# A change to a kernel

A Trainium2 kernel in raw Bass. Each change is traced through the code before it is run; then its result is given, and at the end why.

## The inputs

From the reference program:

~~~python
kernel_name = 'mk_recurrent_d1_jaxref_r4_f577cb'
_drawn_inputs = setup_inputs
def setup_inputs(seed: int=0):
    np.random.seed(seed)
    _w = jnp.asarray
    def _L0_attn_setup():
        import jax, jax.numpy as jnp
        import numpy as np
        NUM_HEADS = 16
        key = jax.random.key(seed)
        ks = jax.random.split(key, 5)
        B, S, H = (2, 512, 256)
        scale = 0.02
        return {'x': jax.random.normal(ks[0], (B, S, H), dtype=jnp.float32), 'w_qkv': jax.random.normal(ks[1], (H, 3 * H), dtype=jnp.float32) * scale, 'b_qkv': jax.random.normal(ks[2], (3 * H,), dtype=jnp.float32) * scale, 'w_out': jax.random.normal(ks[3], (H, H), dtype=jnp.float32) * scale, 'b_out': jax.random.normal(ks[4], (H,), dtype=jnp.float32) * scale}
    _L0_attn_in = _L0_attn_setup()
    def _L0_ffn_setup():
        import jax, jax.numpy as jnp
        import numpy as np
        import math
        D_IN = 256
        FEATURES = (1024, 1024, 256)
        BATCH, SEQ = (8, 512)
        def _conn_dense(kernel_bool, x):
            w = jnp.where(kernel_bool, jnp.float32(1.0), jnp.float32(-1.0))
            return x @ w
        key = jax.random.key(seed)
        kx, kk0, kk1, kk2 = jax.random.split(key, 4)
        x = jax.random.normal(kx, (BATCH, SEQ, D_IN), dtype=jnp.float32)
        k0 = jax.random.randint(kk0, (2 * D_IN, FEATURES[0]), 0, 2).astype(jnp.bool_)
        k1 = jax.random.randint(kk1, (FEATURES[0], FEATURES[1]), 0, 2).astype(jnp.bool_)
        k2 = jax.random.randint(kk2, (FEATURES[1], FEATURES[2]), 0, 2).astype(jnp.bool_)
        s0 = jnp.asarray(1.0 / math.sqrt(2 * D_IN), dtype=jnp.float32)
        s1 = jnp.asarray(1.0 / math.sqrt(FEATURES[0]), dtype=jnp.float32)
        s2 = jnp.asarray(1.0 / math.sqrt(FEATURES[1]), dtype=jnp.float32)
        return {'x': x, 'k0': k0, 'k1': k1, 'k2': k2, 's0': s0, 's1': s1, 's2': s2}
    _L0_ffn_in = _L0_ffn_setup()
    _d = {'L0_attn_x': _L0_attn_in['x'], 'L0_attn_w_qkv': _L0_attn_in['w_qkv'], 'L0_attn_b_qkv': _L0_attn_in['b_qkv'], 'L0_attn_w_out': _L0_attn_in['w_out'], 'L0_attn_b_out': _L0_attn_in['b_out'], 'L0_ffn_k0': _L0_ffn_in['k0'], 'L0_ffn_k1': _L0_ffn_in['k1'], 'L0_ffn_k2': _L0_ffn_in['k2'], 'L0_ffn_s0': _L0_ffn_in['s0'], 'L0_ffn_s1': _L0_ffn_in['s1'], 'L0_ffn_s2': _L0_ffn_in['s2']}
    _x0 = _d['L0_attn_x']
    _d['L0_attn_x'] = jax.random.normal(jax.random.fold_in(jax.random.key(seed), 1), (4, 2048, 256), dtype=_x0.dtype)
    del _x0
    return _d
def setup_inputs(seed=0):
    import zlib
    import numpy as np
    out = dict(_drawn_inputs(seed))
    spreads = {}
    factors = {'L0_attn_w_qkv': 6.412,
     'L0_attn_b_qkv': 6.394,
     'L0_attn_w_out': 4.859,
     'L0_attn_b_out': 5.461}
    for name, (base, spread) in spreads.items():
        noise = np.random.default_rng([zlib.crc32(name.encode()), seed]).standard_normal(out[name].shape)
        drawn = base * np.exp(spread * noise) if base else spread * noise
        out[name] = jnp.asarray(drawn.astype(out[name].dtype))
    for name, factor in factors.items():
        out[name] = (out[name] * factor).astype(out[name].dtype)
    return out
~~~

## The kernel

This version passes the check below. Parts that the changes do not touch are left out, as marked.

~~~python
from contextlib import ExitStack
import numpy as np
import concourse.bass as bass
from concourse import mybir
F32 = mybir.dt.float32
F32R = mybir.dt.float32r
BF16 = mybir.dt.bfloat16
U8 = mybir.dt.uint8
ALU = mybir.AluOpType
ACT = mybir.ActivationFunctionType
AX_X = mybir.AxisListType.X
P = 128
B, S, H = 4, 2048, 256
HEADS, HD = 16, 16
EPS = 1e-5
F0 = 1024
CHUNK = 512
TT = CHUNK // P
NCHUNK = B * S // CHUNK
CPB = S // CHUNK
KH = H // P
KF = F0 // P
GH = 4
NG = HEADS // GH
GROUPS = B * NG
SPLIT = 3
VW = 32
DMA = 16
Q_PARTS = (0, 0, 1, 1, 0, 2)
K_PARTS = (0, 1, 0, 1, 2, 0)
DEPTH = HD * len(Q_PARTS)
DEPTH_MAX = DEPTH + SPLIT
class Scratch:
    def __init__(self, nc):
        self.qk = nc.dram_tensor("qk_parts", [2, SPLIT, B, H, S], BF16, kind="Internal").ap()
        self.v = nc.dram_tensor("v_padded", [B, NG, CPB, P, TT * GH * VW], F32, kind="Internal").ap()
        self.gate = nc.dram_tensor("gate", [KH, P, B * S], F32, kind="Internal").ap()
        self.o = nc.dram_tensor("heads_out", [NCHUNK, P, TT, H], F32, kind="Internal").ap()
def build_identity(pool, identity, done):
    pool.memset(identity[:], 0.0).then_inc(done, 1)
    pool.wait_ge(done, 1)
    pool.affine_select(out=identity[:], in_=identity[:], pattern=[[-1, P]], compare_op=ALU.not_equal,
                       fill=1.0, base=0, channel_multiplier=1).then_inc(done, 1)
def project_and_gate(nc, x, w_qkv, b_qkv, k0, k1, k2, s0, s1, s2, scratch):
    L0, QK, V, L1, L2 = 0, KF, KF + 2 * KH, KF + 2 * KH + TT, 2 * KF + 2 * KH + TT
    PER = L2 + KH
    BANKS = 6
    by_act = [QK <= p < V or p >= L2 for p in range(PER)]
    ACT_PER, DVE_PER = sum(by_act), PER - sum(by_act)
    def freed_in_chunk(p):
        return sum(by_act[q] == by_act[p] for q in range(p + 1))
    LN_STEPS = 4
    with ExitStack() as ctx:
        def sb(name, shape, dt=F32):
            return ctx.enter_context(nc.sbuf_tensor("a_" + name, shape, dt))
        def sem(name):
            return ctx.enter_context(nc.semaphore("a_" + name))
        identity = sb("identity", [P, P])
        wqkv = sb("wqkv", [P, KH, 3 * H])
        bqk = sb("bqk", [P, 2 * KH])
        bv = sb("bv", [P, H])
        scales = sb("scales", [P, 3])
        sign2 = sb("sign2", [P, 4])
        negsign1 = sb("negsign1", [P, 1])
        gate_scale = sb("gate_scale", [P, 3])
        k0s = sb("k0s", [P, 2, KH, F0], U8)
        k1s = sb("k1s", [P, KF, F0], U8)
        k2s = sb("k2s", [P, KF, H], U8)
        w0d = sb("w0d", [P, KH, F0], BF16)
        w0 = sb("w0", [P, KH, F0], F32R)
        w1 = sb("w1", [P, KF, F0], F32R)
        w2 = sb("w2", [P, KF, H], F32R)
        xs = sb("xs", [P, TT, H])
        xn = sb("xn", [P, TT, H])
        stats = sb("stats", [P, TT, 6])
        mean_var = sb("mean_var", [P, TT, 2])
        var = sb("var", [P, TT])
        std = sb("std", [P, TT])
        inv = sb("inv", [P, TT])
        newton = sb("newton", [P, TT])
        rstd = sb("rstd", [P, TT])
        xT = sb("xT", [P, KH, CHUNK])
        xT_hi = sb("xT_hi", [P, KH, CHUNK], F32R)
        xT_lo = sb("xT_lo", [P, KH, CHUNK], F32R)
        u0_hi = sb("u0_hi", [P, KF, CHUNK], F32R)
        u0_lo = sb("u0_lo", [P, KF, CHUNK], F32R)
        u1_hi = sb("u1_hi", [P, KF, CHUNK], F32R)
        u1_lo = sb("u1_lo", [P, KF, CHUNK], F32R)
        qkf = sb("qkf", [P, 2 * KH, CHUNK])
        qk_parts = sb("qk_parts", [P, 2 * KH, SPLIT, CHUNK], BF16)
        v_pad = sb("v_pad", [P, TT, HEADS, VW])
        gT = sb("gT", [P, KH, CHUNK])
        acc = ctx.enter_context(nc.psum_tensor("a_acc", [P, BANKS, CHUNK], F32))
        turned = ctx.enter_context(nc.psum_tensor("a_turned", [P, KH, CHUNK], F32))
        id_done = sem("id_done")
        scales_loaded, biases_loaded = sem("scales_loaded"), sem("biases_loaded")
        wqkv_loaded = sem("wqkv_loaded")
        k0_loaded, k1_loaded, k2_loaded = sem("k0_loaded"), sem("k1_loaded"), sem("k2_loaded")
        signs = sem("signs")
        w0_diff = sem("w0_diff")
        w0_ready, w1_ready, w2_ready = sem("w0_ready"), sem("w1_ready"), sem("w2_ready")
        v_ones = sem("v_ones")
        x_loaded = sem("x_loaded")
        ln_step = sem("ln_step")
        waited = sem("waited")
        var_ready, std_ready = sem("var_ready"), sem("std_ready")
        rstd_ready = sem("rstd_ready")
        xn_ready = sem("xn_ready")
        turned_ready = sem("turned_ready")
        xT_ready = sem("xT_ready")
        x_split = sem("x_split")
        group_ready = sem("group_ready")
        hi_ready = sem("hi_ready")
        act_freed = sem("act_freed")
        dve_freed = sem("dve_freed")
        qk_step = sem("qk_step")
        qk_split = sem("qk_split")
        qk_stored, v_stored, g_stored = sem("qk_stored"), sem("v_stored"), sem("g_stored")
        QK_STORES, V_STORES = 2 * KH, NG
        block = ctx.enter_context(nc.Block())
        x_t = x.rearrange("b s h -> (b s) h")
        @block.sync
        def _(sp):
            def load_x(j):
                src = x_t[bass.ds(j * CHUNK, CHUNK), :].rearrange("(t p) h -> p t h", p=P)
                sp.dma_start(xs[:], src).then_inc(x_loaded, DMA)
            load_x(0)
            sp.dma_start(k0s[:], k0.rearrange("(a k p) f -> p (a k) f", a=2, p=P)
                         .rearrange("p (a k) f -> p a k f", a=2)).then_inc(k0_loaded, DMA)
            sp.dma_start(wqkv[:], w_qkv.rearrange("(k p) f -> p k f", p=P)).then_inc(wqkv_loaded, DMA)
            sp.dma_start(k1s[:], k1.rearrange("(k p) f -> p k f", p=P)).then_inc(k1_loaded, DMA)
            sp.dma_start(k2s[:], k2.rearrange("(k p) f -> p k f", p=P)).then_inc(k2_loaded, DMA)
            def chunk(i, last):
                b, c = i // CPB, i % CPB
                if not last:
                    sp.wait_ge(xn_ready, (i + 1) * TT)
                    load_x(i + 1)
                for k in range(2 * KH):
                    w, ft = k // KH, k % KH
                    sp.wait_ge(qk_split, i * 2 * KH + k + 1)
                    dst = scratch.qk[w, :, bass.ds(b, 1), ft * P:(ft + 1) * P, bass.ds(c * CHUNK, CHUNK)]
                    sp.dma_start(dst.rearrange("s o p n -> p (o s) n"), qk_parts[:, k]).then_inc(qk_stored, DMA)
                sp.wait_ge(dve_freed, (i + 1) * DVE_PER + freed_in_chunk(V + TT - 1))
                for g in range(NG):
                    dst = scratch.v[bass.ds(b, 1), g, bass.ds(c, 1)].rearrange("o c p (t n) -> p (o c t) n", t=TT)
                    sp.dma_start(dst, v_pad[:, :, g * GH:(g + 1) * GH, :].rearrange("p t h w -> p t (h w)")
                                 ).then_inc(v_stored, DMA)
                sp.wait_ge(act_freed, (i + 1) * ACT_PER + freed_in_chunk(PER - 1))
                sp.dma_start(scratch.gate[:, :, bass.ds(i * CHUNK, CHUNK)].rearrange("k p n -> p k n"),
                             gT[:]).then_inc(g_stored, DMA)
            with nc.sync.Fori(0, NCHUNK - 1) as i:
                chunk(i, False)
            chunk(NCHUNK - 1, True)
            sp.wait_ge(qk_stored, (NCHUNK + 1) * QK_STORES * DMA)
            sp.wait_ge(v_stored, (NCHUNK + 1) * V_STORES * DMA)
            sp.wait_ge(g_stored, (NCHUNK + 1) * DMA)
        @block.gpsimd
        def _(pool):
            build_identity(pool, identity, id_done)
            pool.memset(v_pad[:], 0.0).then_inc(v_ones, 1)
            pool.wait_ge(v_ones, 1)
            pool.memset(v_pad[:, :, :, HD:HD + 1], 1.0).then_inc(v_ones, 1)
            pool.wait_ge(k2_loaded, DMA)
            pool.tensor_scalar(w2[:], k2s[:], 2.0, -1.0, ALU.mult, ALU.add).then_inc(w2_ready, 1)
        @block.tensor
        def _(pe):
            def turn(j):
                pe.wait_ge(xn_ready, (j + 1) * TT)
                for ft in range(KH):
                    for t in range(TT):
                        mm = pe.transpose(turned[:, ft, t * P:(t + 1) * P], xn[:, t, ft * P:(ft + 1) * P], identity[:])
                    mm.then_inc(turned_ready, 1)
            def chunk(i, last):
                def bank_of(p):
                    before = max(q for q in range(p - PER, p) if (q % PER) % BANKS == p % BANKS)
                    q = before % PER
                    freed, per = (act_freed, ACT_PER) if by_act[q] else (dve_freed, DVE_PER)
                    pe.wait_ge(freed, (i + (before >= 0)) * per + freed_in_chunk(q))
                    return acc[:, p % BANKS, :]
                pe.wait_ge(x_split, (i + 1) * 2 * KH)
                pe.wait_ge(w0_ready, KH)
                for m in range(KF):
                    out = bank_of(L0 + m)
                    for k in range(KH):
                        for n, part in enumerate((xT_hi, xT_lo)):
                            mm = pe.matmul(out, w0[:, k, m * P:(m + 1) * P], part[:, k, :],
                                           start=(k == 0 and n == 0), stop=(k == KH - 1 and n == 1))
                    mm.then_inc(group_ready, 1)
# ... lines 189 to 202 left out
                for m in range(KF):
                    out = bank_of(L1 + m)
                    for k in range(KF):
                        for n, part in enumerate((u0_hi, u0_lo)):
                            mm = pe.matmul(out, w1[:, k, m * P:(m + 1) * P], part[:, k, :],
                                           start=(k == 0 and n == 0), stop=(k == KF - 1 and n == 1))
                    mm.then_inc(group_ready, 1)
# ... lines 210 to 212 left out
                for m in range(KH):
                    out = bank_of(L2 + m)
                    for k in range(KF):
                        if m == 0:
                            pe.wait_ge(dve_freed, (i + 1) * DVE_PER + freed_in_chunk(L1 + k))
                        for n, part in enumerate((u1_hi, u1_lo)):
                            mm = pe.matmul(out, w2[:, k, m * P:(m + 1) * P], part[:, k, :],
                                           start=(k == 0 and n == 0), stop=(k == KF - 1 and n == 1))
                    mm.then_inc(group_ready, 1)
# ... lines 222 to 227 left out
        def _(act):
# ... lines 229 to 234 left out
            act.sem_inc(act_freed, ACT_PER)
            act.sem_inc(qk_stored, QK_STORES * DMA)
            act.sem_inc(v_stored, V_STORES * DMA)
            act.sem_inc(g_stored, DMA)
            def std_of(j):
                act.wait_ge(var_ready, j + 1)
                act.activation(std[:], var[:], ACT.Sqrt).then_inc(std_ready, 1)
            def copy_turned(j):
                for ft in range(KH):
                    act.wait_ge(turned_ready, j * KH + ft + 1)
                    act.activation(xT[:, ft, :], turned[:, ft, :], ACT.Copy).then_inc(xT_ready, 1)
            def high_parts(i, first, u_hi):
                for m in range(KF):
                    act.wait_ge(group_ready, i * PER + first + m + 1)
                    act.activation(u_hi[:, m, :], acc[:, (first + m) % BANKS, :], ACT.Relu).then_inc(hi_ready, 1)
            def chunk(i, last):
                high_parts(i, L0, u0_hi)
                if not last:
                    std_of(i + 1)
                act.wait_ge(qk_stored, (i + 1) * QK_STORES * DMA)
                for m in range(2 * KH):
                    act.wait_ge(group_ready, i * PER + QK + m + 1)
                    src = acc[:, (QK + m) % BANKS, :]
                    act.activation(qkf[:, m, :], src, ACT.Identity, bias=bqk[:, m:m + 1])
                    act.activation(qk_parts[:, m, 0, :], src, ACT.Identity, bias=bqk[:, m:m + 1]).then_inc(act_freed, 1)
                high_parts(i, L1, u1_hi)
                if not last:
# ... lines 262 to 279 left out
        def _(dve):
# ... lines 281 to 306 left out
            def split_x(j):
                for ft in range(KH):
                    dve.wait_ge(xT_ready, j * KH + ft + 1)
                    dve.tensor_copy(xT_hi[:, ft, :], xT[:, ft, :]).then_inc(x_split, 1)
                    dve.wait_ge(x_split, j * 2 * KH + 2 * ft + 1)
                    dve.tensor_tensor(xT_lo[:, ft, :], xT[:, ft, :], xT_hi[:, ft, :].bitcast(F32),
                                      ALU.subtract).then_inc(x_split, 1)
            def low_parts(i, first, u_hi, u_lo, before):
                for m in range(KF):
                    dve.wait_ge(hi_ready, i * 2 * KF + before + m + 1)
                    dve.scalar_tensor_tensor(u_lo[:, m, :], acc[:, (first + m) % BANKS, :], 0.0,
                                             u_hi[:, m, :].bitcast(F32), ALU.max, ALU.subtract).then_inc(dve_freed, 1)
            def chunk(i, last):
# ... lines 320 to 322 left out
                for m in range(2 * KH):
                    dve.wait_ge(act_freed, (i + 1) * ACT_PER + freed_in_chunk(QK + m))
                    at = (i * 2 * KH + m) * 2
                    dve.tensor_tensor(qkf[:, m, :], qkf[:, m, :], qk_parts[:, m, 0, :], ALU.subtract).then_inc(qk_step, 1)
                    dve.wait_ge(qk_step, at + 1)
                    dve.tensor_copy(qk_parts[:, m, 1, :], qkf[:, m, :]).then_inc(qk_step, 1)
                    dve.wait_ge(qk_step, at + 2)
                    dve.tensor_tensor(qk_parts[:, m, 2, :], qkf[:, m, :], qk_parts[:, m, 1, :],
                                      ALU.subtract).then_inc(qk_split, 1)
                dve.wait_ge(v_stored, (i + 1) * V_STORES * DMA)
                for t in range(TT):
                    dve.wait_ge(group_ready, i * PER + V + t + 1)
                    dve.tensor_tensor(v_pad[:, t, :, 0:HD],
                                      acc[:, (V + t) % BANKS, 0:H].rearrange("p (h d) -> p h d", h=HEADS),
                                      bv[:].rearrange("p (h d) -> p h d", h=HEADS), ALU.add).then_inc(dve_freed, 1)
# ... lines 338 to 369 left out
KB = S // P
S_BANKS, M_PAIRS = 3, 2
BATCH = 1
P_SLOTS = 8
def main_steps():
    out = []
    for c in range(CPB):
        first = TT * c
        order = list(range(KB - 1, first + TT - 1, -1)) + [first + 3, first, first + 2, first + 1]
        for n, kb in enumerate(order):
            cols = min(CHUNK, (kb - first + 1) * P)
            out.append((c, kb, cols, n == 0, n == len(order) - 1))
    return out
def max_units():
    return [(h, ib, kc, max(ib * P, kc * CHUNK))
            for kc in range(CPB) for ib in range(TT * (kc + 1)) for h in range(0, GH, 2)]
def body_order():
    steps, units = main_steps(), max_units()
    batches = [range(s, s + BATCH) for s in range(0, len(steps), BATCH)]
    N = len(batches)
    ends = {n: steps[b[-1]][0] for n, b in enumerate(batches) if steps[b[-1]][4]}
    work = [(kc + 1) * CHUNK - k0 + 30 for _, _, kc, k0 in units]
    size = [sum(steps[s][2] + 200 for s in b) for b in batches]
    NEG = N - 8 // BATCH
    slots = [(NEG + 1 + j) % N for j in range(N)]
    upto, total = [], 0
    for j in slots:
        total += size[j]
        goal = total / sum(size) * sum(work)
        upto.append(next((u for u in range(len(units)) if sum(work[:u + 1]) > goal * 1.0001), len(units)))
    begin = dict(zip(slots, [0] + upto[:-1]))
    end = dict(zip(slots, upto))
    def scores(n, d):
        mine = list(range(begin[n], end[n]))
        later = 1 if d == 0 and n <= NEG else 2 if d == 0 else d + 1
        heads = [(s, h) for s in batches[n] for h in range(GH)]
        at = [1 + round(k * (len(heads) - 1) / max(1, len(mine) - 1)) for k in range(len(mine))]
        for j in range(len(heads) + 1):
            for k, u in enumerate(mine):
                if at[k] == j:
                    yield ("M", later, u)
            if j < len(heads):
                yield ("S", d, *heads[j])
    out = []
    for n in range(N):
        out += [("PV", 0, s) for s in batches[n]]
        if n in ends:
            out += [("load", 2, ends[n]), ("out", 0, ends[n])]
        m = n + 3
        out += scores(m % N, m // N)
        if m == NEG + 1:
            out.append(("negmax", 1))
        if n in ends:
            out.append(("turn", 0, ends[n]))
    return out
def with_chunk(order):
    out = []
    after = {2: "fetch", 8: "heads", 18: "project", 24: "back"}
    for e in order:
        out.append(e)
        if e[0] == "PV" and e[2] in after:
            out.append((after[e[2]], 0, -NG))
    return out
def with_last_chunks(order):
    out, todo = [("fetch", 0, -NG), ("fetch", 0, 1 - CPB)], {4: "heads", 7: "project", 10: "back"}
    chunk, since = -NG, 0
    for e in order:
        out.append(e)
        if e[0] == "PV":
            since += 1
            if since in todo:
                out.append((todo.pop(since), 0, chunk))
        if not todo:
            todo[-1] = None
            after = (1 - CPB if chunk == -NG else chunk + 1) + 1
            if after <= 0:
                out.append(("fetch", 0, after))
        if e[0] == "turn":
            chunk, since = e[2] - CPB + 1, 0
            todo = {1: "heads", 2: "project", 3: "back"}
    return out + [(what, 0, chunk) for what in todo.values()]
def attend_and_combine(nc, x, w_out, b_out, out, scratch):
    steps, units = main_steps(), max_units()
    STEPS, UNITS = len(steps), len(units)
    SCORES = STEPS * GH
    diagonal = [s for s, (c, kb, *_) in enumerate(steps) if kb < TT * (c + 1)]
    last_step = [max(s for s in range(STEPS) if steps[s][0] == c) for c in range(CPB)]
    LOADS = len(Q_PARTS) + len(K_PARTS)
    def in_pairs(order):
        return [e for e in order if e[0] in ("M", "negmax", "turn", "heads", "project", "back")]
    whole = body_order()
    lead = [("M", 0, u) for u in range(UNITS)] + [("negmax", 0)]
    ahead = [(what, d - 1, *arg) for what, d, *arg in whole
             if (what == "S" and d == 1) or (what == "M" and d == 2)]
    lead += ahead
    last_order = with_last_chunks([e for e in whole if e[1] == 0])
    bank = [u % S_BANKS for u in range(SCORES)]
    if SCORES % S_BANKS == 1:
        bank[-1] = 1
    twice = bank + bank
    before = [max(q for q in range(SCORES + u) if twice[q] == bank[u]) - SCORES for u in range(SCORES)]
    with ExitStack() as ctx:
        def sb(name, shape, dt=F32):
            return ctx.enter_context(nc.sbuf_tensor("b_" + name, shape, dt))
        def pb(name, shape):
            return ctx.enter_context(nc.psum_tensor("b_" + name, shape, F32))
        def sem(name):
            return ctx.enter_context(nc.semaphore("b_" + name))
        identity = sb("identity", [P, P])
        identity16 = sb("identity16", [P, P], BF16)
        mask = sb("mask", [P, P], BF16)
        qst = [sb(f"qst{n}", [P, GH, S], BF16) for n in range(2)]
        kst = [sb(f"kst{n}", [P, GH, S], BF16) for n in range(2)]
        vst = [sb(f"vst{n}", [P, KB, GH * VW]) for n in range(2)]
        probs = sb("probs", [P, P_SLOTS, GH, CHUNK])
        part_max = sb("part_max", [P, GH, KB, CPB])
        neg_max = sb("neg_max", [P, P])
        max_rest = sb("max_rest", [GH * KB, P])
        max_parts = sb("max_parts", [GH * KB, SPLIT, P], BF16)
        sums_T = sb("sums_T", [P, CHUNK])
        inv_sum = sb("inv_sum", [P, CPB, TT, GH])
        o_norm = sb("o_norm", [P, CPB, TT, GH, HD])
        wo = sb("wo", [P, KH, H])
        bo = sb("bo", [P, KH])
        heads = [sb(f"heads{n}", [P, TT, H]) for n in range(2)]
        gate = [sb(f"gate{n}", [P, KH, CHUNK]) for n in range(2)]
        xs = [sb(f"xs{n}", [P, TT, H]) for n in range(2)]
        heads_T = sb("heads_T", [P, KH, CHUNK])
        prod_T = sb("prod_T", [P, KH, CHUNK])
        ys = sb("ys", [P, TT, H])
        s_ps, pair_ps = pb("s_ps", [P, S_BANKS, CHUNK]), pb("pair_ps", [P, M_PAIRS, 2, CHUNK])
        pv_ps = pb("pv_ps", [P, CHUNK])
        consts = sem("consts")
        ones = sem("ones")
        padded = sem("padded")
        loaded = [[sem(f"loaded{n}_{c}") for c in range(CPB)] for n in range(2)]
        v_loaded = [sem(f"v_loaded{n}") for n in range(2)]
        s_ready = sem("s_ready")
        exp_done = sem("exp_done")
        waited = sem("waited")
        masked = sem("masked")
        pv_done = sem("pv_done")
        out_done = sem("out_done")
        pair_ready = sem("pair_ready")
        pair_read = sem("pair_read")
        neg_done = sem("neg_done")
        max_step = sem("max_step")
        max_split = sem("max_split")
        max_rows = sem("max_rows")
        inv_done = sem("inv_done")
        o_stored = [sem(f"o_stored{c}") for c in range(CPB)]
        weights = sem("weights")
        fetched = [sem(f"fetched{n}") for n in range(2)]
        FETCHES = 3
        OTHERS = (NG - 1) * GH * HD
        y_stored = sem("y_stored")
        block = ctx.enter_context(nc.Block())
        x_t, out_t = (a.rearrange("b s h -> (b s) h") for a in (x, out))
        def over_groups(engine, body):
            body(0, 0, lead, 0, 0)
            use = len(in_pairs(lead))
            for begin, end, order in ((0, NG, whole), (NG, GROUPS - 2, with_chunk(whole))):
                per = len(in_pairs(order))
                with engine.Fori(begin // 2, end // 2) as pair:
                    for par in range(2):
                        n = 2 * pair + par
                        body(n, par, order, (n - begin) * per + use, (use + par * per) % M_PAIRS)
                use += (end - begin) * per
            for n in range(GROUPS - 2, GROUPS):
                order = last_order
                if n < GROUPS - 1:
                    order = with_chunk([e for e in whole if n + e[1] < GROUPS])
                body(n, n % 2, order, use, use % M_PAIRS)
                use += len(in_pairs(order))
        def tokens_of(pair):
            return pair.rearrange("p k (t h) -> p (k t) h", h=H)
        @block.sync
        def _(sp):
            def load_chunk(n, par, c):
                b, g = n // NG, n % NG
                cols = slice(c * CHUNK, (c + 1) * CHUNK)
                for w, (stack, parts) in enumerate(((qst, Q_PARTS), (kst, K_PARTS))):
                    for r, part in enumerate(parts):
                        src = scratch.qk[w, part, bass.ds(b, 1), bass.ds(g * GH * HD, GH * HD), cols]
                        sp.dma_start(stack[par][r * HD:(r + 1) * HD, :, cols],
                                     src.rearrange("o (h d) n -> d (o h) n", d=HD)).then_inc(loaded[par][c], DMA)
            def load_v(n, par):
                b, g = n // NG, n % NG
                src = scratch.v[bass.ds(b, 1), bass.ds(g, 1)].rearrange("o q c p n -> p (o q c) n")
                sp.dma_start(vst[par][:].rearrange("p (c t) n -> p c (t n)", c=CPB), src).then_inc(v_loaded[par], DMA)
            def body(n, par, order, use, first):
                for what, d, *arg in order:
                    to = (par + d) % 2
                    if what == "negmax":
                        sp.wait_ge(max_split, n + d + 1)
                        for part in range(SPLIT):
                            row = DEPTH + part
                            sp.dma_start(qst[to][row:row + 1, :, :].rearrange("o h (i c) -> o (h i) c", c=P),
                                         max_parts[:, part, :]).then_inc(max_rows, DMA)
                        use = use + 1
                    elif what == "load":
                        c = arg[0]
                        sp.wait_ge(pv_done, (n + 1) * STEPS + last_step[c] + 1)
                        load_chunk(n + d, to, c)
                        if c == CPB - 1:
                            load_v(n + d, to)
                    elif what == "fetch":
                        i, to = n + arg[0], (par + arg[0]) % 2
                        sp.dma_start(gate[to][:], scratch.gate[:, :, bass.ds(i * CHUNK, CHUNK)].rearrange("k p n -> p k n")
                                     ).then_inc(fetched[to], DMA)
                        sp.dma_start(xs[to][:], tokens(x_t, i)).then_inc(fetched[to], DMA)
                        if arg[0] == -NG:
                            for c in range(CPB):
                                sp.wait_ge(o_stored[c], (n // NG * NG + 1) * DMA)
                            cols = H
                        else:
                            sp.wait_ge(o_stored[i % CPB], GROUPS * DMA)
                            cols = OTHERS
                        sp.dma_start(heads[to][:, :, 0:cols],
                                     scratch.o[bass.ds(i, 1), :, :, 0:cols].rearrange("o p t n -> p (o t) n")
                                     ).then_inc(fetched[to], DMA)
                    elif what in ("M", "heads", "project"):
                        use = use + 1
                    elif what == "back":
                        use = use + 1
                        sp.wait_ge(pair_read, use)
                        sp.dma_start(tokens(out_t, n + arg[0]), ys[:]).then_inc(y_stored, DMA)
                    elif what == "turn":
                        c = arg[0]
                        b, g = n // NG, n % NG
                        use = use + 1
                        if order is last_order:
                            continue
                        sp.wait_ge(pair_read, use)
                        dst = scratch.o[bass.ds(b * CPB + c, 1), :, :, bass.ds(g * GH * HD, GH * HD)]
                        sp.dma_start(dst.rearrange("o p t n -> p (o t) n"),
                                     o_norm[:, c].rearrange("p t h d -> p t (h d)")).then_inc(o_stored[c], DMA)
            def tokens(a, i):
                return a[bass.ds(i * CHUNK, CHUNK), :].rearrange("(t p) h -> p t h", p=P)
            for n in range(2):
                for c in range(CPB):
# ... lines 611 to 620 left out
        def _(pool):
# ... lines 622 to 629 left out
            for n in range(2):
                pool.memset(kst[n][DEPTH:DEPTH_MAX, :, :], 1.0).then_inc(ones, 1)
                pool.wait_ge(ones, n + 1)
            with nc.gpsimd.Fori(0, GROUPS) as n:
                for s in diagonal:
                    cols = steps[s][2]
                    pool.wait_ge(exp_done, n * SCORES + (s + 1) * GH)
                    pool.sem_inc(waited, 1)
                    at = probs[:, s % P_SLOTS, :, cols - P:cols]
                    pool.affine_select(out=at, in_=at, pattern=[[0, GH], [-1, P]], compare_op=ALU.is_ge,
                                       fill=0.0, base=0, channel_multiplier=1).then_inc(masked, 1)
        @block.tensor
        def _(pe):
            pe.wait_ge(consts, 5)
            pe.wait_ge(padded, 1)
            def body(n, par, order, use, first):
                uses = 0
                def next_pair():
                    nonlocal uses
                    if order is not lead or uses >= M_PAIRS:
                        pe.wait_ge(pair_read, use + uses - M_PAIRS + 1)
                    uses += 1
                    return pair_ps[:, (first + uses - 1) % M_PAIRS]
                for what, d, *arg in order:
                    g, to = n + d, (par + d) % 2
                    if what == "S":
                        s, h = arg
                        c, kb, cols, _, _ = steps[s]
                        u = s * GH + h
                        if u == 0:
                            if order is lead:
                                pe.wait_ge(ones, 2)
                            pe.wait_ge(max_rows, (g + 1) * SPLIT * DMA)
                        if order is not lead or before[u] >= 0:
                            pe.wait_ge(exp_done, g * SCORES + before[u] + 1)
                        pe.matmul(s_ps[:, bank[u], 0:cols], kst[to][0:DEPTH_MAX, h, kb * P:(kb + 1) * P],
                                  qst[to][0:DEPTH_MAX, h, c * CHUNK:c * CHUNK + cols],
                                  start=True, stop=True).then_inc(s_ready, 1)
                    elif what == "M":
                        u = arg[0]
                        h0, ib, kc, k0 = units[u]
                        if u == 0 or units[u - 1][2] != kc:
                            pe.wait_ge(loaded[to][kc], (g // 2 + 1) * LOADS * DMA)
                        out = next_pair()[:, :, 0:(kc + 1) * CHUNK - k0]
                        on_diagonal = ib >= TT * kc
# ... lines 675 to 678 left out
                        for j in range(2):
                            mm = pe.matmul(out[:, j], qst[to][0:DEPTH, h0 + j, ib * P:(ib + 1) * P],
                                           kst[to][0:DEPTH, h0 + j, k0:(kc + 1) * CHUNK],
                                           start=not on_diagonal, stop=True, skip_group_check=on_diagonal)
                        mm.then_inc(pair_ready, 1)
# ... lines 684 to 687 left out
                    elif what == "PV":
                        s = arg[0]
                        c, kb, cols, start, stop = steps[s]
                        if s == 0:
                            pe.wait_ge(v_loaded[par], (n // 2 + 1) * DMA)
                        pe.wait_ge(exp_done, n * SCORES + (s + 1) * GH)
                        if s in diagonal:
                            pe.wait_ge(masked, n * len(diagonal) + diagonal.index(s) + 1)
                        if start:
                            pe.wait_ge(out_done, n * CPB + c + 1)
                        for h in range(GH):
                            mm = pe.matmul(pv_ps[h * VW:(h + 1) * VW, 0:cols], vst[par][:, kb, h * VW:(h + 1) * VW],
                                           probs[:, s % P_SLOTS, h, 0:cols], start=start, stop=stop)
                        mm.then_inc(pv_done, 1)
                    elif what == "heads":
                        out = next_pair()
                        to = (par + arg[0]) % 2
                        pe.wait_ge(fetched[to], ((n + arg[0]) // 2 + 1) * FETCHES * DMA)
                        if arg[0] != -NG:
                            pe.wait_ge(pair_read, use + turned)
                        for ft in range(KH):
                            for t in range(TT):
                                mm = pe.transpose(out[:, ft, t * P:(t + 1) * P], heads[to][:, t, ft * P:(ft + 1) * P],
                                                  identity[:])
                        mm.then_inc(pair_ready, 1)
# ... lines 713 to 723 left out
                    elif what == "back":
                        out = next_pair()
                        pe.wait_ge(pair_read, use + combining)
                        for t in range(TT):
                            for ft in range(KH):
                                mm = pe.transpose(tokens_of(out)[:, t, ft * P:(ft + 1) * P],
                                                  prod_T[:, ft, t * P:(t + 1) * P], identity[:])
                        mm.then_inc(pair_ready, 1)
                    elif what == "turn":
# ... lines 733 to 740 left out
        def _(act):
# ... lines 742 to 745 left out
            act.sem_inc(y_stored, DMA)
            def body(n, par, order, use, first):
                for what, d, *arg in order:
                    g = n + d
                    if what == "S":
                        s, h = arg
                        cols = steps[s][2]
                        u = s * GH + h
                        if h == 0:
                            act.wait_ge(pv_done, (g + 1) * STEPS + s - P_SLOTS + 1)
                        act.wait_ge(s_ready, g * SCORES + u + 1)
                        act.activation(probs[:, s % P_SLOTS, h, 0:cols], s_ps[:, bank[u], 0:cols], ACT.Exp,
                                       scale=HD ** -0.5).then_inc(exp_done, 1)
                    elif what == "out":
                        act.wait_ge(pv_done, (n + 1) * STEPS + last_step[arg[0]] + 1)
# ... lines 761 to 763 left out
        def _(dve):
            dve.memset(neg_max[:, GH * KB:], 0.0).then_inc(padded, 1)
            def body(n, par, order, use, first):
                uses = 0
                def next_pair():
                    nonlocal uses
                    dve.wait_ge(pair_ready, use + uses + 1)
                    uses += 1
                    return pair_ps[:, (first + uses - 1) % M_PAIRS]
                for what, d, *arg in order:
                    g = n + d
# ... lines 775 to 778 left out
                    elif what == "negmax":
                        rows = neg_max[:, 0:GH * KB].rearrange("p (h i) -> p h i", h=GH)
                        dve.wait_ge(pair_read, use + uses)
                        for c in range(CPB):
                            blocks = slice(c * TT, (c + 1) * TT)
                            last = dve.tensor_reduce(rows[:, :, blocks], part_max[:, :, blocks, c:CPB], AX_X, ALU.max,
                                                     negate=True)
                        last.then_inc(neg_done, 1)
                        src = next_pair()[0:GH * KB, 0, 0:P]
                        dve.tensor_copy(max_parts[:, 0, :], src).then_inc(max_step, 1)
                        dve.wait_ge(max_step, 2 * g + 1)
                        dve.tensor_tensor(max_rest[:], src, max_parts[:, 0, :], ALU.subtract).then_inc(pair_read, 1)
                        dve.wait_ge(pair_read, use + uses)
                        dve.tensor_copy(max_parts[:, 1, :], max_rest[:]).then_inc(max_step, 1)
# ... lines 793 to 797 left out
                    elif what == "project":
                        src = next_pair()
                        dve.wait_ge(weights, 2 * DMA)
                        to = (par + arg[0]) % 2
                        dve.wait_ge(fetched[to], ((n + arg[0]) // 2 + 1) * FETCHES * DMA)
                        for m in range(KH):
                            last = dve.scalar_tensor_tensor(prod_T[:, m, :], src[:, m], bo[:, m:m + 1], gate[to][:, m, :],
                                                            ALU.add, ALU.mult)
                        last.then_inc(pair_read, 1)
                    elif what == "back":
                        src = next_pair()
                        dve.wait_ge(y_stored, (n + arg[0] + 1) * DMA)
                        dve.tensor_tensor(ys[:], tokens_of(src), xs[(par + arg[0]) % 2][:], ALU.add).then_inc(pair_read, 1)
                    elif what == "turn":
                        c = arg[0]
# ... lines 813 to 815 left out
                        else:
                            dve.wait_ge(o_stored[c], (n + 1) * DMA)
                            dst = o_norm[:, c]
                        dve.reciprocal(inv_sum[:, c], src[:, :, :, HD]).then_inc(inv_done, 1)
                        dve.wait_ge(inv_done, n * CPB + c + 1)
                        dve.tensor_tensor(dst, src[:, :, :, 0:HD],
# ... lines 822 to 824 left out
def build(nc, a, out):
    scratch = Scratch(nc)
    project_and_gate(nc, a["L0_attn_x"], a["L0_attn_w_qkv"], a["L0_attn_b_qkv"], a["L0_ffn_k0"], a["L0_ffn_k1"],
                     a["L0_ffn_k2"], a["L0_ffn_s0"], a["L0_ffn_s1"], a["L0_ffn_s2"], scratch)
    attend_and_combine(nc, a["L0_attn_x"], a["L0_attn_w_out"], a["L0_attn_b_out"], out, scratch)
INPUTS = ("L0_attn_x", "L0_attn_w_qkv", "L0_attn_b_qkv", "L0_attn_w_out", "L0_attn_b_out",
          "L0_ffn_k0", "L0_ffn_k1", "L0_ffn_k2", "L0_ffn_s0", "L0_ffn_s1", "L0_ffn_s2")
def kernel(**inputs):
# ... lines 833 to 837 left out
    for name in INPUTS:
# ... lines 839 to 841 left out
        args[name] = nc.dram_tensor(name, array.shape, mybir.dt.from_np(array.dtype), kind="ExternalInput").ap()
    out = nc.dram_tensor("out", [B, S, H], F32, kind="ExternalOutput").ap()
# ... lines 844 to 847 left out
~~~

## The check

Each version is built for the chip and then run in the instruction-level simulator with its race detector on. The run must end, and the outputs must be finite and agree with the reference within bounds. A version can fail by a data race, a semaphore race, a deadlock, NaN or inf, wrong values, a read of memory that it has not written, or a refusal by the build. The simulator fills memory that was never written with NaN and refuses most reads of bytes that still belong to an earlier tile.

## Change 1, to the kernel above

~~~diff
--- before.py
+++ after.py
@@ -26,13 +26,13 @@
 SPLIT = 3
 VW = 32
 DMA = 16
-Q_PARTS = (0, 0, 1, 1, 0, 2)
-K_PARTS = (0, 1, 0, 1, 2, 0)
+Q_PARTS = (0, 0, 0, 1, 1, 2)
+K_PARTS = (0, 1, 2, 0, 1, 0)
 DEPTH = HD * len(Q_PARTS)
 DEPTH_MAX = DEPTH + SPLIT
 class Scratch:
     def __init__(self, nc):
-        self.qk = nc.dram_tensor("qk_parts", [2, SPLIT, B, H, S], BF16, kind="Internal").ap()
+        self.qk = nc.dram_tensor("qk_parts", [2, B, H, len(Q_PARTS), S], BF16, kind="Internal").ap()
         self.v = nc.dram_tensor("v_padded", [B, NG, CPB, P, TT * GH * VW], F32, kind="Internal").ap()
         self.gate = nc.dram_tensor("gate", [KH, P, B * S], F32, kind="Internal").ap()
         self.o = nc.dram_tensor("heads_out", [NCHUNK, P, TT, H], F32, kind="Internal").ap()
@@ -116,7 +116,7 @@
         qk_step = sem("qk_step")
         qk_split = sem("qk_split")
         qk_stored, v_stored, g_stored = sem("qk_stored"), sem("v_stored"), sem("g_stored")
-        QK_STORES, V_STORES = 2 * KH, NG
+        QK_STORES, V_STORES = 2 * KH * SPLIT, NG
         block = ctx.enter_context(nc.Block())
         x_t = x.rearrange("b s h -> (b s) h")
         @block.sync
@@ -138,8 +138,14 @@
                 for k in range(2 * KH):
                     w, ft = k // KH, k % KH
                     sp.wait_ge(qk_split, i * 2 * KH + k + 1)
-                    dst = scratch.qk[w, :, bass.ds(b, 1), ft * P:(ft + 1) * P, bass.ds(c * CHUNK, CHUNK)]
-                    sp.dma_start(dst.rearrange("s o p n -> p (o s) n"), qk_parts[:, k]).then_inc(qk_stored, DMA)
+                    for part in range(SPLIT):
+                        first, count = Q_PARTS.index(part), Q_PARTS.count(part)
+                        dst = scratch.qk[w, bass.ds(b, 1), ft * P:(ft + 1) * P, first:first + count,
+                                         bass.ds(c * CHUNK, CHUNK)].rearrange("o p r n -> (o p) r n")
+                        src = qk_parts[:, k, 0:count]
+                        if w == 0:
+                            src = qk_parts[:, k, part:part + 1].to_broadcast([P, count, CHUNK])
+                        sp.dma_start(dst, src).then_inc(qk_stored, DMA)
                 sp.wait_ge(dve_freed, (i + 1) * DVE_PER + freed_in_chunk(V + TT - 1))
                 for g in range(NG):
                     dst = scratch.v[bass.ds(b, 1), g, bass.ds(c, 1)].rearrange("o c p (t n) -> p (o c t) n", t=TT)
@@ -454,7 +460,7 @@
     SCORES = STEPS * GH
     diagonal = [s for s, (c, kb, *_) in enumerate(steps) if kb < TT * (c + 1)]
     last_step = [max(s for s in range(STEPS) if steps[s][0] == c) for c in range(CPB)]
-    LOADS = len(Q_PARTS) + len(K_PARTS)
+    LOADS = 2
     def in_pairs(order):
         return [e for e in order if e[0] in ("M", "negmax", "turn", "heads", "project", "back")]
     whole = body_order()
@@ -548,11 +554,10 @@
             def load_chunk(n, par, c):
                 b, g = n // NG, n % NG
                 cols = slice(c * CHUNK, (c + 1) * CHUNK)
-                for w, (stack, parts) in enumerate(((qst, Q_PARTS), (kst, K_PARTS))):
-                    for r, part in enumerate(parts):
-                        src = scratch.qk[w, part, bass.ds(b, 1), bass.ds(g * GH * HD, GH * HD), cols]
-                        sp.dma_start(stack[par][r * HD:(r + 1) * HD, :, cols],
-                                     src.rearrange("o (h d) n -> d (o h) n", d=HD)).then_inc(loaded[par][c], DMA)
+                for w, stack in enumerate((qst, kst)):
+                    src = scratch.qk[w, bass.ds(b, 1), bass.ds(g * GH * HD, GH * HD), :, cols]
+                    sp.dma_start(stack[par][0:DEPTH, :, cols],
+                                 src.rearrange("o (h d) r n -> (d r) (o h) n", d=HD)).then_inc(loaded[par][c], DMA)
             def load_v(n, par):
                 b, g = n // NG, n % NG
                 src = scratch.v[bass.ds(b, 1), bass.ds(g, 1)].rearrange("o q c p n -> p (o q c) n")
~~~

### Trace

1. The hunks in order.
- `Q_PARTS` and `K_PARTS` are permuted. `DEPTH` stays 96 and `DEPTH_MAX` stays 99.
- `scratch.qk` changes from `[2, SPLIT, B, H, S]` to `[2, B, H, 6, S]` in DRAM.
- `QK_STORES` goes from 4 to 12, which touches `qk_stored`.
- The store of `qk_parts[:, k]` becomes three DMAs per `k`, the Q side with a broadcast source.
- `LOADS` goes from 12 to 2, which touches `loaded[par][c]`.
- `load_chunk` issues one DMA per stack into `stack[par][0:DEPTH, :, cols]`.

2. Part pairs. The old rows gave (Q,K) pairs (0,0), (0,1), (1,0), (1,1), (0,2), (2,0). The new ones give (0,0), (0,1), (0,2), (1,0), (1,1), (2,0). The set of products is the same, and only the summation order changes.

3. Does the store place the right part in each slot `r`? `Q_PARTS.index(part), Q_PARTS.count(part)` gives part 0: first 0, count 3; part 1: first 3, count 2; part 2: first 5, count 1.
- For `w == 0` the source repeats `part`, so slots hold 0,0,0,1,1,2, which is `Q_PARTS`.
- For `w == 1` the source is `qk_parts[:, k, 0:count]`, so slots hold 0,1,2 then 0,1 then 0, which is `K_PARTS`.
All six slots are written for every row and column, so `scratch.qk` has no unwritten hole.

4. Shapes of the store. The destination index yields [1, 128, count, 512], and `"o p r n -> (o p) r n"` makes [128, count, 512]. The `o` dimension has size one. The passing code merged such a dimension with a larger one in `"s o p n -> p (o s) n"`, where the strides were not nested either, so the builder accepts it. The K source is [128, count, 512]. The Q source is `part:part+1`, [128, 1, 512], broadcast to the same shape with step 0 in the middle dimension. Is a repeating source legal? The Trainium skill's DMA page says a destination must name each element once but a source may repeat. Dim 0 of the SBUF side is still the partition and no later dimension steps partitions. BF16 goes to BF16, so SP needs no cast. That `to_broadcast` accepts this form is not printed elsewhere; nothing shown speaks against it.

5. Do any two stores collide? For fixed `w`, slots 0:3, 3:5 and 5:6 are disjoint. `ft` separates rows 0:128 from 128:256. `b` and `c` come from `i // CPB` and `i % CPB`: i=0 gives (0,0), i=7 gives (1,3), i=15 gives (3,3). Every destination is written once, so no order between the DMAs is needed.

6. Are the store's sources complete? `sp.wait_ge(qk_split, i * 2 * KH + k + 1)` precedes all three DMAs. The increment sits on the DVE write of part 2 for that `k`. That write follows `dve.wait_ge(qk_step, at + 2)` for part 1, and the act_freed wait for part 0. All three parts have landed.

7. Is `qk_parts` reused too early? ACT runs `act.sem_inc(qk_stored, QK_STORES * DMA)`, a seed of 192. Chunk i waits for `(i + 1) * 192`. Stores per chunk are 4 values of `k` times 3 parts = 12 DMAs, 192 increments.
- i=0: the wait for 192 is met by the seed.
- i=1: 384 is the seed plus all of chunk 0.
- i=7: 1536 is the seed plus chunks 0 to 6.
- i=15: 3072 is the seed plus chunks 0 to 14.
Could chunk i's own stores fill the count? They wait on `qk_split` of chunk i, which depends on ACT's writes after this wait. So only the complete total meets it. DVE's writes of parts 1 and 2 follow ACT's `act_freed` increments and are covered by the same wait.

8. End of the first phase. `sp.wait_ge(qk_stored, (NCHUNK + 1) * QK_STORES * DMA)` is 17 * 192 = 3264, and the seed plus 16 chunks gives exactly 3264. Every DRAM write has landed before SP's stream goes on to the loads. Is 3264 too large for a semaphore? `exp_done` already reaches 16 * 160 = 2560; the Trainium skill does not give a maximum. The seed and waits scale with the same constant.

9. Load geometry. `scratch.qk[w, bass.ds(b, 1), bass.ds(g * GH * HD, GH * HD), :, cols]` is [1, 64, 6, 512]. After `"o (h d) r n -> (d r) (o h) n"`, `d` steps 6 * 2048 = 12288 elements and `r` steps 2048. Since 6 * 2048 = 12288, `(d r)` is one dimension of 96 at step 2048. `(o h)` has 4 at step 16 * 12288. The result is [96, 4, 512], matching `stack[par][0:96, :, cols]` of GH = 4. SBUF partitions are walked by dim 0 alone.

10. Does the new row order break the contraction? Partition d * 6 + r now replaces r * 16 + d. Partition 0 holds d=0, Q0 against K0; partition 8 holds d=1, r=2, Q0 against K2; partition 95 holds d=15, r=5, Q2 against K0. Both stacks use the same mapping, so each product has matching `d` and head. The matmuls read `[0:DEPTH]` for "M" and `[0:DEPTH_MAX]` for "S", sums over all rows, insensitive to permutation. Rows 96 to 98 are written by "negmax" at `row = DEPTH + part` and by the ones memset of `kst`; the new load ends at row 95 and leaves them alone.

11. Load counts. Each `loaded[par][c]` receives two DMAs, 32 increments, per group of that parity. PE waits for `(g // 2 + 1) * LOADS * DMA`: g=0 gives 32, g=8 gives 160, g=15 gives 256. Could a partial count from a later load satisfy one? The load for group n + 2 waits on `pv_done` of group n's last step in chunk c, which lies behind group n's "M" and its wait. So at most one group's loads are outstanding per semaphore, and the full sum means both stacks landed.

12. Overwriting the stack. The load wait `(n + 1) * STEPS + last_step[c] + 1` is unchanged. It covers "S" reads of these columns through exp and PV: query chunk c is used only by steps of c. Key columns of chunk c are used by steps of chunks 0 to c, since `order` descends to `first`. Columns and partitions written are the same bytes as before. The initial calls sit in left-out lines 611 to 620; the visible loop head enumerates n and c, and the signature `load_chunk(n, par, c)` is unchanged.

13. Hardware limits. A load has 96 * 4 = 384 runs of 1 KiB, far below 65,535 descriptors per engine; a store has at most 128 * 3 runs. SBUF and PSUM allocations do not grow.

14. Weighing. No fault was found. The riskiest new access is the single load that merges `(d r)` across a K side built from parts 0:count. It is closed by the 12288 stride match and the slot assignment of step 3, with completion held by `LOADS = 2`. Remaining doubt lies in the builder's handling of `to_broadcast` in a DMA. The forecast is that the version passes.

Verdict before the run: it passes the check (chance of passing: 89 in 100).

### Result

The version passed the check.

## Why change 1 passed

A near version was refused by the build:

~~~text
AssertionError: Cannot rearrange SBTensorHandle or PSumTensorHandle across different partitions
  line 832, in build: attend_and_combine(nc, a["L0_attn_x"], a["L0_attn_w_out"], a["L0_attn_b_out"], out, scratch)
  line 547, in attend_and_combine: @block.sync
  line 614, in _: load_chunk(n, n, c)
  line 557, in load_chunk: to = stack[par][r * HD:(r + count) * HD, :, cols].rearrange("(s d) h n -> s d h n", d=HD)
~~~

From that version to this one (the hunks that bear on the fault; 2 others are left out):

~~~diff
--- before.py
+++ after.py
@@ -33,5 +33,5 @@
 class Scratch:
     def __init__(self, nc):
-        self.qk = nc.dram_tensor("qk_parts", [2, SPLIT, B, H, S], BF16, kind="Internal").ap()
+        self.qk = nc.dram_tensor("qk_parts", [2, B, H, len(Q_PARTS), S], BF16, kind="Internal").ap()
         self.v = nc.dram_tensor("v_padded", [B, NG, CPB, P, TT * GH * VW], F32, kind="Internal").ap()
         self.gate = nc.dram_tensor("gate", [KH, P, B * S], F32, kind="Internal").ap()
@@ -139,6 +139,12 @@
                     w, ft = k // KH, k % KH
                     sp.wait_ge(qk_split, i * 2 * KH + k + 1)
-                    dst = scratch.qk[w, :, bass.ds(b, 1), ft * P:(ft + 1) * P, bass.ds(c * CHUNK, CHUNK)]
-                    sp.dma_start(dst.rearrange("s o p n -> p (o s) n"), qk_parts[:, k]).then_inc(qk_stored, DMA)
+                    for part in range(SPLIT):
+                        first, count = Q_PARTS.index(part), Q_PARTS.count(part)
+                        dst = scratch.qk[w, bass.ds(b, 1), ft * P:(ft + 1) * P, first:first + count,
+                                         bass.ds(c * CHUNK, CHUNK)].rearrange("o p r n -> (o p) r n")
+                        src = qk_parts[:, k, 0:count]
+                        if w == 0:
+                            src = qk_parts[:, k, part:part + 1].to_broadcast([P, count, CHUNK])
+                        sp.dma_start(dst, src).then_inc(qk_stored, DMA)
                 sp.wait_ge(dve_freed, (i + 1) * DVE_PER + freed_in_chunk(V + TT - 1))
                 for g in range(NG):
@@ -550,11 +555,8 @@
                 b, g = n // NG, n % NG
                 cols = slice(c * CHUNK, (c + 1) * CHUNK)
-                rows = bass.ds(g * GH * HD, GH * HD)
-                for r, count in RUNS:
-                    q = scratch.qk[0, Q_PARTS[r], bass.ds(b, 1), rows, cols].rearrange("o (h d) n -> o d h n", d=HD)
-                    k = scratch.qk[1, 0:count, bass.ds(b, 1), rows, cols].rearrange("s o (h d) n -> (s o) d h n", d=HD)
-                    for stack, src in ((qst, q.to_broadcast([count, HD, GH, CHUNK])), (kst, k)):
-                        to = stack[par][r * HD:(r + count) * HD, :, cols].rearrange("(s d) h n -> s d h n", d=HD)
-                        sp.dma_start(to, src).then_inc(loaded[par][c], DMA)
+                for w, stack in enumerate((qst, kst)):
+                    src = scratch.qk[w, bass.ds(b, 1), bass.ds(g * GH * HD, GH * HD), :, cols]
+                    sp.dma_start(stack[par][0:DEPTH, :, cols],
+                                 src.rearrange("o (h d) r n -> (d r) (o h) n", d=HD)).then_inc(loaded[par][c], DMA)
             def load_v(n, par):
                 b, g = n // NG, n % NG
~~~

The easiest place to break was the merged load. The stack must hold six parts of sixteen depths over 96 partitions, and the part order must be made without giving an SBUF operand a second partition dimension. The line that keeps this right is `sp.dma_start(stack[par][0:DEPTH, :, cols],`. The SBUF side is only sliced, and `"o (h d) r n -> (d r) (o h) n"` acts on DRAM.

There `r` steps 2048 elements and `d` steps 6 * 2048 = 12288, so `(d r)` is one dimension of 96 at step 2048. The layout `[2, B, H, len(Q_PARTS), S]` and the three stores per `k` make that possible. Both stacks share the row order, so each product stays paired.

The near version kept the split-part scratch and wrote `.rearrange("(s d) h n -> s d h n", d=HD)` on `stack[par][r * HD:(r + count) * HD, :, cols]`. The message refuses exactly that line: "Cannot rearrange SBTensorHandle or PSumTensorHandle across different partitions". The deciding rule comes from the message. The Trainium skill's DMA page gives the chip's side: the partition comes from dim 0 only, and later partition steps mis-address. That outcome is not run here.

The trace in hindsight. The forecast was right. Step 9 decided it, with step 4's note that no later SBUF dimension steps partitions; step 3 fixed the slots. The counts recompute: 12 stores give 192 per chunk, 17 * 192 = 3264, and two loads give 32, 160 and 256. One reason is false. Step 12 says "`order` descends to `first`"; the list ends `[first + 3, first, first + 2, first + 1]`, so the last key block is `first + 1`. Every block is still at least `first`, so its conclusion stands. Step 12 also rested on left-out initial calls; the traceback prints `load_chunk(n, n, c)`, which fits the signature. Step 4 guessed that the builder takes the rearranged destination, and left `to_broadcast` open; the pass settles both for build and simulator. The count of 3264 is likewise accepted there.

To carry over. When several SBUF loads are merged into one DMA, check that the SBUF side is a plain partition slice and that any split or merge of the row order is done on the DRAM side with strides that nest. Then recount the stores, the seed and the waits against the new DMA counts.
